# A change to a kernel

A Trainium2 kernel in raw Bass. Each change is traced through the code before it is run; then its result is given, and at the end why.

## The inputs

From the reference program:

~~~python
kernel_name = 'mk_audio_tower_d1_tok_audfeat1024_r4_b59509'
~~~

The reference program's inputs, by name, type and shape:

~~~text
x: float32 [64, 1, 750]
L0_tok_w1: float32 [32, 1, 15]
L0_tok_b1: float32 [32]
L0_tok_w2: float32 [64, 32, 7]
L0_tok_b2: float32 [64]
L0_tok_w3: float32 [256, 64, 9]
L0_tok_b3: float32 [256]
L0_tok_w4: float32 [256, 8, 3]
L0_tok_b4: float32 [256]
L0_tok_w5: float32 [256, 256, 1]
L0_tok_b5: float32 [256]
L0_tok_rope_freqs: float32 [8]
L0_tok_norm_w: float32 [256]
L0_attn_w_qkv: float32 [256, 3072]
L0_attn_w_out: float32 [1024, 256]
L0_attn_b_out: float32 [256]
L0_attn_ln_gamma: float32 [256]
L0_attn_ln_beta: float32 [256]
L0_ffn_Wg: float32 [256, 8]
L0_ffn_W1: float32 [8, 256, 512]
L0_ffn_W2: float32 [8, 512, 256]
~~~

## The kernel

This version passes the check below. Parts that the changes do not touch are left out, as marked.

~~~python
from contextlib import ExitStack
import concourse.bass as bass
from concourse import mybir
F32 = mybir.dt.float32
F32R = mybir.dt.float32r
BF16 = mybir.dt.bfloat16
ALU = mybir.AluOpType
ACT = mybir.ActivationFunctionType
AX = mybir.AxisListType
P = 128
CLIPS = 64
FRAMES = 5
DIM = 256
KC = DIM // P
HEADS, HEAD_DIM = 32, 32
INNER = HEADS * HEAD_DIM
HC = INNER // P
EXPERTS, HIDDEN = 8, 512
HK = HIDDEN // P
Q4 = 4
GROUP_CLIPS = 6
GT = GROUP_CLIPS * FRAMES
GROUPS = -(-CLIPS // GROUP_CLIPS)
STACKS = -(-GROUPS // Q4)
SLOTS = STACKS * P
TOK = GROUPS * GT
FULL_GROUPS = CLIPS // GROUP_CLIPS
REST_CLIPS = CLIPS - FULL_GROUPS * GROUP_CLIPS
C1, K1, S1, PAD1 = 32, 15, 8, 7
PER = 4
WINDOW = S1 * (PER - 1) + K1
WINDOW_ROWS = 64
L1 = 94
BLOCKS = 24
C2, K2, PAD2 = 64, 7, 3
L2 = 24
C3, K3, S3, PAD3 = 256, 9, 5, 4
PAIRS = (K3 + 1) // 2
H2_COLS = PAD3 + L2 + 1
BANK = 512
C1_STEP = BANK // CLIPS
C_PARTS = BLOCKS // C1_STEP
PAIR_COUNT = HC // 2
UNITS = STACKS * PAIR_COUNT
DEPTH = 3
SCOLS = 2 * GT
PROJ_BANK = 4
SHARED_PV = 3
OUT_BANK = (7, 3, 0)
TURN_BANK = (7, 7, 7)
UP_BANK = (1, 2, 3, 0)
WARM = (5, 3, 20, 4, 0, 0)
POOL_STORES = (1, 3, 5)
RAW_SLOTS, SPLIT_SLOTS = 4, 3
ECOLS = KC * HIDDEN + HK * DIM
PIECES = 4
PIECE = ECOLS // PIECES
SCALE = float(HEAD_DIM) ** -0.5
PI = 3.14159265358979
TWO_PI_HI, TWO_PI_MID, TWO_PI_LO = 6.28125, 1.9353071693331003e-03, 1.025271e-11
ROUNDER = 12582912.0
LN_EPS, RMS_EPS, ATT_EPS, TOP_EPS = 1e-5, 1e-8, 1e-6, 1e-8
COL_B1, COL_B2, COL_B3, COL_B4, COL_FRAME, COL_FREQ, COL_PHASE, COL_SIGN, SMALL = 0, 1, 2, 4, 6, 7, 39, 71, 103
ROW_NORM, ROW_BOUT, ROW_GAMMA, ROW_BETA, ROW_B5, ROWS = range(6)
def unit_of(u):
    s, p = divmod(u, PAIR_COUNT)
    return s, p, min(Q4, GROUPS - Q4 * s)
def pv_bank(u):
    return 0 if u < SHARED_PV or u == UNITS - 2 else PROJ_BANK
def build(nc, xw, small, w2, w3, w45, rows, consts, w_qkv, w_out, W1, W2, out):
    with ExitStack() as ctx:
        def sb(name, shape, dt=F32, life=ctx):
            return life.enter_context(nc.sbuf_tensor(name, shape, dt))
        def sem(name):
            return ctx.enter_context(nc.semaphore(name))
        with ExitStack() as conv:
            xw_s = sb("xw_s", [WINDOW_ROWS, P + BLOCKS * CLIPS], life=conv)
            w2_s = sb("w2_s", [P, 2, C2], life=conv)
            w3_s = sb("w3_s", [P, PAIRS, C3], life=conv)
            w45_s = sb("w45_s", [P, KC * 3 * P + KC * DIM], life=conv)
            h1 = sb("h1", [P, (BLOCKS + 1) * CLIPS], life=conv)
            h2 = sb("h2", [P, H2_COLS, CLIPS], life=conv)
            h3 = sb("h3", [P, KC, FRAMES + 2, CLIPS], life=conv)
            h4 = sb("h4", [P, KC, SLOTS], life=conv)
        raw = sb("raw", [P, RAW_SLOTS, ECOLS])
        w4_s = w45_s[:, 0:KC * 3 * P].rearrange("p (m j o) -> p m j o", m=KC, j=3)
        w5_s = w45_s[:, KC * 3 * P:].rearrange("p (k o) -> p k o", k=KC)
        sb("conv_rest", [P, 1280])
        with ExitStack() as early:
            qkv_raw = sb("qkv_raw", [P, KC, 3 * INNER], life=early)
        att_hi = sb("att_hi", [P, HC, SLOTS], F32R)
        att_lo = sb("att_lo", [P, HC, SLOTS], F32R)
        with ExitStack() as early:
            qkv_hi = sb("qkv_hi", [P, KC, 3 * INNER], F32R, life=early)
            qkv_lo = sb("qkv_lo", [P, KC, 3 * INNER], F32R, life=early)
        exp_hi = sb("exp_hi", [P, SPLIT_SLOTS, ECOLS], F32R)
        exp_lo = sb("exp_lo", [P, SPLIT_SLOTS, ECOLS], F32R)
        with ExitStack() as early:
            qT = sb("qT", [P, HC, TOK], life=early)
            kT = sb("kT", [P, HC, TOK], life=early)
            v_s = sb("v_s", [P, STACKS, INNER], life=early)
        hid_hi = sb("hid_hi", [P, 2 * HK, SLOTS], F32R)
        hid_lo = sb("hid_lo", [P, 2 * HK, SLOTS], F32R)
# ... lines 104 to 107 left out
        wout_lo = sb("wout_lo", [P, HC, DIM], F32R)
        small_s = sb("small_s", [P, SMALL])
        ones_s = sb("ones_s", [1, P])
        rows_s = sb("rows_s", [P, ROWS, DIM])
# ... lines 112 to 139 left out
        gate_lo = sb("gate_lo", [P, KC, EXPERTS], F32R)
        zeros = sb("zeros", [P, BANK], BF16)
        logit = sb("logit", [P, STACKS, EXPERTS])
        gmax = sb("gmax", [P, STACKS])
        gsum = sb("gsum", [P, STACKS])
        gprob = sb("gprob", [P, STACKS, 16])
        gtop = sb("gtop", [P, STACKS, 8])
        gfind = sb("gfind", [P, STACKS, 8])
        gleft = sb("gleft", [P, STACKS, 16])
        comb = sb("comb", [P, STACKS, EXPERTS])
        ps = ctx.enter_context(nc.psum_tensor("ps", [P, 8, BANK], F32))
        ld_x = [sem(f"ld_x{c}") for c in range(C_PARTS)]
        ld_small, ld_w2, ld_w3, ld_w45 = sem("ld_small"), sem("ld_w2"), sem("ld_w3"), sem("ld_w45")
        ld_rows, ld_consts = sem("ld_rows"), sem("ld_consts")
        ld_qkv = [sem(f"ld_qkv{i}") for i in range(6)]
        ld_raw = [sem(f"ld_raw{i}") for i in range(RAW_SLOTS)]
        pad_zero, end_zero = sem("pad_zero"), sem("end_zero")
        const_ready, prob_zero = sem("const_ready"), sem("prob_zero")
        conv1_mm, conv1_act = sem("conv1_mm"), sem("conv1_act")
        conv2_mm, conv2_act, conv2_up = sem("conv2_mm"), sem("conv2_act"), sem("conv2_up")
        conv3_mm, conv3_act = sem("conv3_mm"), sem("conv3_act")
        conv4_mm, conv4_act = sem("conv4_mm"), sem("conv4_act")
        conv5_mm, conv5_act = sem("conv5_mm"), sem("conv5_act")
        angle, sines, table_ready = sem("angle"), sem("sines"), sem("table_ready")
        gate_split, zeros_ready = sem("gate_split"), sem("zeros_ready")
        rope_part, rope_y = sem("rope_part"), sem("rope_y")
        squares, rstd_var = sem("squares"), sem("rstd_var")
        root = [sem(f"root{i}") for i in range(4)]
        stat_ready = [None] + [sem(f"stat_ready{i}") for i in range(1, 4)]
        mv_ready = [None] + [sem(f"mv_ready{i}") for i in range(1, 4)]
        h_ready = sem("h_ready")
        xn_ready, xT_mm, xT_high, xT_low = sem("xn_ready"), sem("xT_mm"), sem("xT_high"), sem("xT_low")
        raw_low_pool = sem("raw_low_pool")
        qkv_high, qkv_low, qkv_low_pool = sem("qkv_high"), sem("qkv_low"), sem("qkv_low_pool")
        proj_mm, proj_out = sem("proj_mm"), sem("proj_out")
# ... lines 175 to 184 left out
        def v(s, *halves):
            return ("project", [("v", s, half) for half in halves])
        def qk(p, first=0, end=4):
            return ("project", [(kind, hc) for hc in (2 * p, 2 * p + 1) for kind in "qk"][first:end])
        plan = [v(0, 0), ("turn 1", 1), v(0, 1), ("turn 1", 2), qk(0),
                ("scores", 0), qk(1),
# ... lines 191 to 203 left out
        items = [it for what, some in plan if what == "project" for it in some]
        item_at = {it: i for i, it in enumerate(items)}
        def done_before(kind, step):
            return sum(what == kind for what, _ in plan[:plan.index(step)])
        piece_order = [4, 5, 0, 2, 1, 3]
        DVE_LOW = 4
        def piece_of(it):
            if it[0] == "v":
                return 4 + it[2]
            return (0 if it[0] == "q" else 2) + it[1] // 4
        split_after = {u: [] for u in range(UNITS)}
        for n in range(PIECES * (1 + SPLIT_SLOTS)):
            split_after[n if n < PIECES else PIECES + 1 + (n - PIECES) // 2].append(divmod(n, PIECES))
        def for_pool(j, piece):
            return 1 <= j <= SPLIT_SLOTS and piece % 2 == 1
        def low_count(j, pieces, of_pool):
            order = [divmod(n, PIECES) for n in range(PIECES * j + pieces)]
            return sum(for_pool(*it) == of_pool for it in order)
        def steps_of(u):
            at = plan.index(("scores", u))
            end = plan.index(("scores", u + 1)) if u + 1 < UNITS else len(plan)
            return plan[at + 1:end]
        def moving(x, kc, first=0, end=GROUPS):
            return x[:, kc, :].rearrange("p (g t) -> p g t", t=32)[:, first:end, 0:GT]
        def down_at(e, s):
            if e == EXPERTS - 1:
                return ps[:, (6, 7, 0)[s], 0:DIM]
            return ps[:, 4 + 2 * (e % 2) + s // 2, DIM * (s % 2):DIM * (s % 2) + DIM]
        def pads(x):
            g = x.rearrange("p n (g t) -> p n g t", t=32)
            return g[:, :, 0:GROUPS, GT:], g[:, :, GROUPS, :]
        def product(pe, dst, pairs, start=True):
            for i, ((w_hi, w_lo), (x_hi, x_lo)) in enumerate(pairs):
                pe.matmul(dst, w_hi, x_hi, start=(start and i == 0), stop=False)
                pe.matmul(dst, w_hi, x_lo, start=False, stop=False)
                last = pe.matmul(dst, w_lo, x_hi, start=False, stop=(i == len(pairs) - 1))
            return last
        def att_copy(dst, u):
            s, p, quads = unit_of(u)
            base = pv_bank(u)
            d = dst[:, 2 * p:2 * p + 2, P * s:P * (s + 1)].rearrange("p c (q i) -> p q c i", q=Q4)
            a = ps[:, base:base + Q4, 0:SCOLS].rearrange("p q (c t) -> p q c t", t=GT)
            return d[:, 0:quads, :, 0:GT], a[:, 0:quads]
# ... lines 247 to 249 left out
        def _(sp):
            for c in range(C_PARTS):
                a = slice(P + BANK * c if c else 0, P + BANK * (c + 1))
                sp.dma_start(xw_s[:, a], xw[:, a]).then_inc(ld_x[c], 16)
                if c == 0:
                    sp.dma_start(small_s[:], small).then_inc(ld_small, 16)
            sp.dma_start(w2_s[:], w2).then_inc(ld_w2, 16)
            sp.dma_start(w3_s[:], w3).then_inc(ld_w3, 16)
            qkv_v = w_qkv.rearrange("(k p) n -> p k n", p=P)
            def load_qkv(some):
                for i in some:
                    a = slice(BANK * i, BANK * (i + 1))
                    sp.dma_start(qkv_raw[:, :, a], qkv_v[:, :, a]).then_inc(ld_qkv[i], 16)
            load_qkv(piece_order[0:2])
            sp.dma_start(w45_s[:], w45).then_inc(ld_w45, 16)
            sp.dma_start(rows_s[:].rearrange("p a b -> p (a b)"), rows.broadcast_to([P, ROWS * DIM])).then_inc(ld_rows, 16)
            load_qkv(piece_order[2:6])
            sp.dma_start(consts_s[:], consts).then_inc(ld_consts, 16)
            sp.wait_ge(conv5_mm, STACKS)
            for j in range(EXPERTS + 1):
                slot = j % RAW_SLOTS
                if j >= RAW_SLOTS:
                    sp.wait_ge(raw_high, PIECES * (j - RAW_SLOTS + 1))
                    sp.wait_ge(raw_low, low_count(j - RAW_SLOTS, PIECES, False))
                    if j > RAW_SLOTS:
                        sp.wait_ge(raw_low_pool, low_count(j - RAW_SLOTS, PIECES, True))
                if j == 0:
                    sp.dma_start(raw[:, slot, :].rearrange("p (k d) -> p k d", k=HC),
                                 w_out.rearrange("(k p) d -> p k d", p=P)).then_inc(ld_raw[slot], 32)
                    continue
                e = j - 1
                sp.dma_start(raw[:, slot, 0:KC * HIDDEN].rearrange("p (k n) -> p k n", k=KC),
                             W1[e].rearrange("(k p) n -> p k n", p=P)).then_inc(ld_raw[slot], 16)
                sp.dma_start(raw[:, slot, KC * HIDDEN:].rearrange("p (k n) -> p k n", k=HK),
                             W2[e].rearrange("(k p) n -> p k n", p=P)).then_inc(ld_raw[slot], 16)
            for g in range(GROUPS):
                s, q = divmod(g, Q4)
                if g in POOL_STORES:
                    continue
                sp.wait_ge(mixed, STACKS * (EXPERTS - 1) + s + 1)
                n = min(GT, CLIPS * FRAMES - GT * g)
                sp.dma_start(out_rows[GT * g:GT * g + n, :], h[32 * q:32 * q + n, s, :]).then_inc(stored, 16)
            by_pool = len(POOL_STORES)
            sp.wait_ge(stored, 16 * (GROUPS - by_pool))
            sp.wait_ge(stored_pool, 16 * by_pool)
        @block.tensor
        def _(pe):
            def keep_warm(n, bank, columns=BANK):
                for _ in range(n):
                    pe.matmul(ps[:, bank, 0:columns], zeros[:, 0:P], zeros[:, 0:columns], start=True, stop=True)
            pe.wait_ge(zeros_ready, 1)
            keep_warm(WARM[0], 7)
            for c in range(C_PARTS):
                pe.wait_ge(ld_x[c], 16)
                pe.matmul(ps[:, c, :], xw_s[:, 0:P], xw_s[:, P + BANK * c:P + BANK * (c + 1)], start=True, stop=True)\
                  .then_inc(conv1_mm, 1)
            pe.wait_ge(ld_w2, 16)
            pe.wait_ge(pad_zero, 1)
            pe.wait_ge(end_zero, 1)
            for c in range(C_PARTS):
                pe.wait_ge(conv1_act, c + 1)
                for b in range(2):
                    at = (C1_STEP * c + b) * CLIPS
                    mm = pe.matmul(ps[0:C2, 3 + c, :], w2_s[:, b, :], h1[:, at:at + BANK], start=(b == 0), stop=(b == 1))
                mm.then_inc(conv2_mm, 1)
            keep_warm(WARM[1], 7)
            pe.wait_ge(ld_w3, 16)
            pe.wait_ge(pad_zero, 3)
            pe.wait_ge(conv2_act, C_PARTS)
            pe.wait_ge(conv2_up, C_PARTS)
            for m in range(KC):
                for j in range(PAIRS):
                    k = P if 2 * j + 1 < K3 else C2
                    x = h2[0:k, 2 * j:2 * j + S3 * (FRAMES - 1) + 1:S3, :]
                    mm = pe.matmul(ps[:, 6 + m, 0:FRAMES * CLIPS], w3_s[0:k, j, P * m:P * (m + 1)], x,
                                   start=(j == 0), stop=(j == PAIRS - 1))
                mm.then_inc(conv3_mm, 1)
            pe.wait_ge(ld_w45, 16)
            for m in range(KC):
                pe.wait_ge(conv3_act, m + 1)
                for j in range(3):
                    mm = pe.matmul(ps[:, m, 0:FRAMES * CLIPS], w4_s[:, m, j, :], h3[:, m, j:j + FRAMES, :],
                                   start=(j == 0), stop=(j == 2))
                mm.then_inc(conv4_mm, 1)
            pe.wait_ge(const_ready, 1)
            pe.wait_ge(ld_rows, 16)
            for s in range(STACKS):
                pe.matmul(ps[:, 2 + s, 0:DIM], ones_s[:], rows_s[0:1, ROW_B5, :], start=True, stop=False)
            pe.wait_ge(conv4_act, KC)
            for s in range(STACKS):
                for k in range(KC):
                    mm = pe.matmul(ps[:, 2 + s, 0:DIM], h4[:, k, P * s:P * (s + 1)], w5_s[:, k, :],
                                   start=False, stop=(k == KC - 1))
                mm.then_inc(conv5_mm, 1)
            def turn(n, s, bank):
                pe.wait_ge(xn_ready, STACKS * n + s + 1)
                for k in range(KC):
                    mm = pe.transpose(ps[:, bank, P * k:P * (k + 1)], xn[:, s, P * k:P * (k + 1)], ident_s)
                mm.then_inc(xT_mm, 1)
            def split_ready(n):
                pe.wait_ge(xT_high, n)
                pe.wait_ge(xT_low, n)
            def project(some):
                for it in some:
                    i = item_at[it]
                    piece = piece_order.index(piece_of(it)) + 1
                    pe.wait_ge(qkv_high, piece)
                    if piece <= DVE_LOW:
                        pe.wait_ge(qkv_low, piece)
                    else:
                        pe.wait_ge(qkv_low_pool, piece - DVE_LOW)
                    if i >= 4:
                        pe.wait_ge(proj_out, i - 3)
                    bank = PROJ_BANK + i % 4
                    if it[0] == "v":
                        _, s, half = it
                        at = 2 * INNER + half * BANK
                        mm = product(pe, ps[:, bank, :],
                                     [((xT_hi[:, k, P * s:P * (s + 1)], xT_lo[:, k, P * s:P * (s + 1)]),
                                       (qkv_hi[:, k, at:at + BANK], qkv_lo[:, k, at:at + BANK])) for k in range(KC)])
                    else:
                        at = (0 if it[0] == "q" else INNER) + it[1] * P
                        mm = product(pe, ps[:, bank, 0:TOK],
                                     [((qkv_hi[:, k, at:at + P], qkv_lo[:, k, at:at + P]),
                                       (moving(xT_hi, k), moving(xT_lo, k))) for k in range(KC)])
                    mm.then_inc(proj_mm, 1)
            def scores(u):
                s, p, quads = unit_of(u)
# ... lines 378 to 388 left out
                for hcl in range(2):
                    for q in range(quads):
                        g = Q4 * s + q
                        for b in range(Q4):
                            rows_ = slice(32 * b, 32 * b + 32)
                            mm = pe.matmul(ps[32 * q:32 * q + GT, b, GT * hcl:GT * (hcl + 1)],
                                           qT[rows_, 2 * p + hcl, GT * g:GT * (g + 1)],
                                           kT[rows_, 2 * p + hcl, GT * g:GT * (g + 1)],
                                           start=False, stop=True, skip_group_check=True)
                mm.then_inc(score_mm, 1)
            def pv(u):
                s, p, quads = unit_of(u)
# ... lines 401 to 411 left out
                else:
                    pe.wait_ge(att_high, u if u < UNITS - 2 else u - 1)
                    pe.wait_ge(att_low, u if u < UNITS - 2 else u - 1)
                base = pv_bank(u)
                for hcl in range(2):
                    for b in range(Q4):
                        head = 4 * (2 * p + hcl) + b
                        for q in range(quads):
                            mm = pe.matmul(ps[32 * b:32 * b + 32, base + q, GT * hcl:GT * (hcl + 1)],
                                           v_s[32 * q:32 * q + GT, s, 32 * head:32 * head + 32],
                                           probT[32 * q:32 * q + GT, u % DEPTH, 2 * b + hcl, 0:GT],
                                           start=True, stop=True)
                mm.then_inc(pv_mm, 1)
            def out_project(s):
                pe.wait_ge(att_high, PAIR_COUNT * (s + 1))
# ... lines 427 to 446 left out
            for what, arg in plan:
# ... lines 448 to 469 left out
                elif what == "warm":
                    pe.wait_ge(out_read, outs)
                    keep_warm(arg, 7)
            def up(e, first=0, end=GROUPS):
                pe.wait_ge(raw_high, PIECES * (e + 1) + PIECES // 2)
                pe.wait_ge(raw_low, low_count(e + 1, PIECES // 2, False))
# ... lines 476 to 478 left out
                for m in range(HK):
# ... lines 480 to 485 left out
                    for k in range(KC):
                        at = k * HIDDEN + P * m
                        x = [t[:, k, 32 * first:] if last else moving(t, k, first, end) for t in (xT_hi, xT_lo)]
                        pairs.append(((exp_hi[:, slot, at:at + P], exp_lo[:, slot, at:at + P]), x))
                    mm = product(pe, ps[:, UP_BANK[n % 4], GT * first:GT * first + P if last else GT * end], pairs)
                    if end == GROUPS:
                        mm.then_inc(up_mm, 1)
            def gate(s):
                a = slice(P * s, P * (s + 1))
                product(pe, ps[:, 6, EXPERTS * s:EXPERTS * (s + 1)],
                        [((xT_hi[:, k, a], xT_lo[:, k, a]), (gate_hi[:, k, :], gate_lo[:, k, :]))
                         for k in range(KC)]).then_inc(gate_mm, 1)
            def down(e):
# ... lines 499 to 506 left out
                for s in range(STACKS):
                    pairs = []
                    for k in range(HK):
                        at = KC * HIDDEN + k * DIM
                        n = HK * (e % 2) + k
                        pairs.append(((hid_hi[:, n, P * s:P * (s + 1)], hid_lo[:, n, P * s:P * (s + 1)]),
                                      (exp_hi[:, slot, at:at + DIM], exp_lo[:, slot, at:at + DIM])))
                    product(pe, down_at(e, s), pairs).then_inc(down_mm, 1)
            split_ready(STACKS + 2)
# ... lines 516 to 530 left out
                down(e)
        @block.scalar
        def _(act):
            b1 = small_s[:, COL_B1:COL_B1 + 1]
            act.wait_ge(ld_small, 16)
            for c in range(C_PARTS):
                act.wait_ge(conv1_mm, c + 1)
                at, n = (C1_STEP * c + 1) * CLIPS, BANK
                if c == C_PARTS - 1:
                    n = BANK - CLIPS
                    act.activation(h1[0:64, at + n:at + BANK], ps[0:64, c, n:BANK], ACT.Gelu, bias=b1[0:64, :])
                act.activation(h1[:, at:at + n], ps[:, c, 0:n], ACT.Gelu, bias=b1).then_inc(conv1_act, 1)
            act.wait_ge(pad_zero, 2)
            for c in range(C_PARTS):
                act.wait_ge(conv2_mm, c + 1)
                at = PAD3 + C1_STEP * c
                act.activation(h2[0:C2, at:at + C1_STEP, :].rearrange("p a b -> p (a b)"), ps[0:C2, 3 + c, :], ACT.Gelu,
                               bias=small_s[0:C2, COL_B2:COL_B2 + 1]).then_inc(conv2_act, 1)
            act.wait_ge(angle, 8)
            act.activation(table[:], ang[:, 5, :], ACT.Sin).then_inc(sines, 1)
            for m in range(KC):
                act.wait_ge(conv3_mm, m + 1)
                act.activation(h3[:, m, 1:1 + FRAMES, :].rearrange("p a b -> p (a b)"), ps[:, 6 + m, 0:FRAMES * CLIPS],
                               ACT.Gelu, bias=small_s[:, COL_B3 + m:COL_B3 + m + 1]).then_inc(conv3_act, 1)
            act.wait_ge(pad_zero, 4)
            for m in range(KC):
                act.wait_ge(conv4_mm, m + 1)
                bias = small_s[:, COL_B4 + m:COL_B4 + m + 1]
                src = ps[:, m, 0:FRAMES * CLIPS].rearrange("p (t b) -> p b t", t=FRAMES)
                dst = h4[:, m, :].rearrange("p (g i) -> p g i", i=32)
                full = FULL_GROUPS * GROUP_CLIPS
                act.activation(dst[:, 0:FULL_GROUPS, 0:GT].rearrange("p g (b t) -> p g b t", t=FRAMES),
                               src[:, 0:full, :].rearrange("p (g b) t -> p g b t", b=GROUP_CLIPS), ACT.Gelu, bias=bias)
                act.activation(dst[:, FULL_GROUPS, 0:REST_CLIPS * FRAMES].rearrange("p (b t) -> p b t", t=FRAMES),
                               src[:, full:CLIPS, :], ACT.Gelu, bias=bias).then_inc(conv4_act, 1)
            for s in range(STACKS):
                act.wait_ge(conv5_mm, s + 1)
                act.activation(x5[:, s, :], ps[:, 2 + s, 0:DIM], ACT.Gelu).then_inc(conv5_act, 1)
            for s in range(STACKS):
                act.wait_ge(rope_y, s + 1)
                act.activation(xn[:, s, :], ropa[:, s, :], ACT.Square, accum_out=ssq[:, s:s + 1]).then_inc(squares, 1)
            def turned(n, s, bank):
                act.wait_ge(xT_mm, STACKS * n + s + 1)
                src = ps[:, bank, 0:KC * P].rearrange("p (k i) -> p k i", k=KC)
                act.activation(xT_hi[:, :, P * s:P * (s + 1)], src, ACT.Copy).then_inc(xT_high, 1)
            def copy_out(some):
                for it in some:
                    i = item_at[it]
                    act.wait_ge(proj_mm, i + 1)
                    bank = PROJ_BANK + i % 4
                    if it[0] == "v":
                        dst, src = v_s[:, it[1], BANK * it[2]:BANK * (it[2] + 1)], ps[:, bank, :]
                    else:
                        dst, src = (qT if it[0] == "q" else kT)[:, it[1], :], ps[:, bank, 0:TOK]
                    act.activation(dst, src, ACT.Copy).then_inc(proj_out, 1)
            def exponentials(u):
                act.wait_ge(s_shift, u + 1)
                e = prob[:, u % DEPTH, :, 0:GT]
                act.activation(e, e, ACT.Exp, scale=SCALE).then_inc(s_exp, 1)
            def attended(u):
                act.wait_ge(pv_mm, u + 1)
                if u == 0:
                    act.wait_ge(att_zero, 1)
                dst, src = att_copy(att_hi, u)
                act.activation(dst, src, ACT.Copy).then_inc(att_high, 1)
            def split(j, piece):
                act.wait_ge(ld_raw[j % RAW_SLOTS], 32 * (j // RAW_SLOTS + 1))
                if j >= 1:
                    if j <= SPLIT_SLOTS:
                        act.wait_ge(proj_mm, len(items))
                    else:
                        act.wait_ge(down_mm, STACKS * (j - SPLIT_SLOTS))
                a = slice(PIECE * piece, PIECE * (piece + 1))
                dst = wout_hi[:].rearrange("p k d -> p (k d)") if j == 0 else exp_hi[:, (j - 1) % SPLIT_SLOTS, :]
                act.activation(dst[:, a], raw[:, j % RAW_SLOTS, a], ACT.Copy).then_inc(raw_high, 1)
            def follow(steps):
                for what, arg in steps:
                    if what == "project":
                        copy_out(arg)
                    elif what == "turn 1":
                        turned(0, arg, arg)
                    elif what == "pv":
                        attended(arg)
                    elif what == "turn 2":
                        turned(1, arg, TURN_BANK[arg])
# ... lines 616 to 623 left out
            for e in range(EXPERTS):
                for m in range(HK):
                    n = HK * e + m
                    act.wait_ge(up_mm, n + 1)
                    if n >= 2:
                        act.wait_ge(sq_done, n - 1)
                        act.wait_ge(hid_high, n - 1)
                    ahead = TOK if e else 2 * Q4 * GT
                    if e == 0:
                        act.activation(relu[:, n % 2, ahead:].rearrange("p (g t) -> p g t", t=GT),
# ... lines 634 to 638 left out
                        act.wait_ge(down_mm, STACKS * (e - 1))
                    if n == 0:
                        act.wait_ge(pad_zero, 5)
                    dst = hid_hi[:, n % (2 * HK), :].rearrange("p (g t) -> p g t", t=32)[:, 0:GROUPS, 0:GT]
                    act.activation(dst, relu[:, n % 2, :].rearrange("p (g t) -> p g t", t=GT), ACT.Square)\
                       .then_inc(hid_high, 1)
                if e == 0:
                    act.wait_ge(g_step, 3)
                    act.activation(logit[:], logit[:], ACT.Exp).then_inc(g_exp, 1)
                if e >= 1 and e + 3 <= EXPERTS:
                    for piece in range(PIECES):
                        split(e + 3, piece)
        @block.gpsimd
        def _(pool):
            pool.memset(h1[:, 0:CLIPS], 0.0).then_inc(pad_zero, 1)
            pool.memset(h2[:, 0:PAD3, :], 0.0)
            pool.memset(h2[:, PAD3 + L2 - 1:, :], 0.0).then_inc(pad_zero, 1)
            pool.memset(h3[:, :, 0:FRAMES + 2:FRAMES + 1, :], 0.0).then_inc(pad_zero, 1)
            pool.memset(h4[:], 0.0).then_inc(pad_zero, 1)
            pool.memset(ones_s[:], 1.0).then_inc(const_ready, 1)
            pool.memset(power[:], -0.5)
            pool.memset(gprob[:], -1.0)
            pool.memset(gfind[:], -1.0)
            pool.memset(prob[:], 0.0).then_inc(prob_zero, 1)
            for n, i in list(enumerate(piece_order))[DVE_LOW:]:
                a = slice(BANK * i, BANK * (i + 1))
                pool.wait_ge(qkv_high, n + 1)
                pool.tensor_tensor(qkv_lo[:, :, a], qkv_raw[:, :, a], qkv_hi[:, :, a].bitcast(F32), ALU.subtract)\
                    .then_inc(qkv_low_pool, 1)
            n_root = [0]
            def inverse_root(kind, s, src, scale, eps):
                pool.tensor_scalar(var[:, kind, s:s + 1], src, scale, eps, ALU.mult, ALU.add).then_inc(rstd_var, 1)
                n_root[0] += 1
                pool.wait_ge(rstd_var, n_root[0])
                pool.tensor_tensor(rstd[:, kind, s:s + 1], var[:, kind, s:s + 1], power[:, 0:1], ALU.pow)\
                    .then_inc(root[kind], 1)
            def rms_root(s):
                pool.wait_ge(squares, s + 1)
                inverse_root(0, s, ssq[:, s:s + 1], 1.0 / DIM, RMS_EPS)
            def ln_root(kind, s):
                pool.wait_ge(mv_ready[kind], s + 1)
                inverse_root(kind, s, mv[:, kind - 1, s, 1:2], 1.0, ATT_EPS if kind == 2 else LN_EPS)
            rms_root(0)
            rms_root(1)
# ... lines 683 to 688 left out
            pool.tensor_copy(maskk_s[:], maskk_f).then_inc(const_ready, 1)
            pool.wait_ge(qkv_low, DVE_LOW)
            pool.wait_ge(qkv_low_pool, len(piece_order) - DVE_LOW)
            for x in (att_hi, att_lo):
                for pad in pads(x[:].bitcast(F32)):
# ... lines 694 to 697 left out
            def normed(u):
                pool.wait_ge(s_inv, u + 1)
                e = prob[:, u % DEPTH, :, 0:GT]
                pool.tensor_tensor(e, e, ssum[:, u % DEPTH, :, None].broadcast_to([P, Q4 * 2, GT]), ALU.mult)\
                    .then_inc(s_norm, 1)
            def split(j, piece):
                a = slice(PIECE * piece, PIECE * (piece + 1))
                slot = (j - 1) % SPLIT_SLOTS
                pool.wait_ge(raw_high, PIECES * j + piece + 1)
                pool.tensor_tensor(exp_lo[:, slot, a], raw[:, j % RAW_SLOTS, a], exp_hi[:, slot, a].bitcast(F32),
                                   ALU.subtract).then_inc(raw_low_pool, 1)
            for u in range(UNITS):
# ... lines 710 to 714 left out
                for what, arg in steps_of(u):
# ... lines 716 to 721 left out
                    elif what == "clear":
                        pool.wait_ge(pv_mm, UNITS)
                        for x in (hid_hi, hid_lo):
                            for pad in pads(x[:].bitcast(F32)):
                                ms = pool.memset(pad, 0.0)
                        ms.then_inc(pad_zero, 1)
            ln_root(2, 2)
            ln_root(3, 2)
# ... lines 730 to 734 left out
            for g in range(GROUPS):
                s, q = divmod(g, Q4)
                if g in POOL_STORES:
                    pool.wait_ge(mixed, STACKS * (EXPERTS - 1) + s + 1)
                    n = min(GT, CLIPS * FRAMES - GT * g)
                    pool.dma_start(out_rows[GT * g:GT * g + n, :], h[32 * q:32 * q + n, s, :]).then_inc(stored_pool, 16)
        @block.vector
        def _(dve):
            dve.memset(zeros[:], 0.0).then_inc(zeros_ready, 1)
            dve.memset(h1[64:P, BLOCKS * CLIPS:], 0.0).then_inc(end_zero, 1)
            dve.wait_ge(ld_small, 16)
            phase = small_s[:, COL_PHASE:COL_PHASE + 32]
            n_angle = [0]
            def angle_step(ins):
                n_angle[0] += 1
                ins.then_inc(angle, 1)
                dve.wait_ge(angle, n_angle[0])
            angle_step(dve.tensor_scalar(ang[:, 0, :], small_s[:, COL_FREQ:COL_FREQ + 32], small_s[:, COL_FRAME:COL_FRAME + 1], None, ALU.mult))
            angle_step(dve.tensor_tensor(ang[:, 1, :], ang[:, 0, :], phase, ALU.add))
            angle_step(dve.tensor_scalar(ang[:, 2, :], ang[:, 1, :], 1.0 / (2 * PI), ROUNDER, ALU.mult, ALU.add))
            angle_step(dve.tensor_scalar(ang[:, 2, :], ang[:, 2, :], ROUNDER, None, ALU.subtract))
            angle_step(dve.scalar_tensor_tensor(out=ang[:, 3, :], in0=ang[:, 2, :], scalar=-TWO_PI_HI, in1=ang[:, 0, :],
                                                op0=ALU.mult, op1=ALU.add))
            angle_step(dve.scalar_tensor_tensor(out=ang[:, 4, :], in0=ang[:, 2, :], scalar=-TWO_PI_MID, in1=ang[:, 3, :],
                                                op0=ALU.mult, op1=ALU.add))
            angle_step(dve.tensor_tensor(ang[:, 3, :], ang[:, 4, :], phase, ALU.add))
            angle_step(dve.tensor_scalar(ang[:, 5, :], ang[:, 3, :], 3.1415925, -3.1415925, ALU.min, ALU.max))
            def round_qkv(n):
                a = slice(BANK * piece_order[n], BANK * (piece_order[n] + 1))
                dve.wait_ge(ld_qkv[piece_order[n]], 16)
                dve.tensor_copy(qkv_hi[:, :, a], qkv_raw[:, :, a]).then_inc(qkv_high, 1)
            def rest_qkv(n):
                a = slice(BANK * piece_order[n], BANK * (piece_order[n] + 1))
                dve.wait_ge(qkv_high, n + 1)
                dve.tensor_tensor(qkv_lo[:, :, a], qkv_raw[:, :, a], qkv_hi[:, :, a].bitcast(F32), ALU.subtract)\
                   .then_inc(qkv_low, 1)
            def up_half(c):
                dve.wait_ge(conv2_act, c + 1)
                at = PAD3 + C1_STEP * c
                dve.tensor_copy(h2[C2:P, at - 1:at - 1 + C1_STEP, :], h2[0:C2, at:at + C1_STEP, :]).then_inc(conv2_up, 1)
            dve.wait_ge(pad_zero, 2)
            round_qkv(0)
            up_half(0)
            rest_qkv(0)
            up_half(1)
            round_qkv(1)
            up_half(2)
            rest_qkv(1)
            for n in (2, 3):
                round_qkv(n)
                rest_qkv(n)
            dve.wait_ge(sines, 1)
            dve.tensor_tensor(table[:], table[:], small_s[:, COL_SIGN:COL_SIGN + 32], ALU.mult).then_inc(table_ready, 1)
            for n in (4, 5):
                round_qkv(n)
            cos_b, sin_b = (table[:, None, i:i + 16].broadcast_to([P, 16, 16]) for i in (0, 16))
            dve.wait_ge(table_ready, 1)
            def rope_products(s):
                dve.wait_ge(conv5_act, s + 1)
                x, a, b = (t[:, s, :].rearrange("p (h d) -> p h d", d=16) for t in (x5, ropa, ropb))
                dve.tensor_tensor(a, x, cos_b, ALU.mult).then_inc(rope_part, 1)
                for i in range(2):
                    dve.tensor_tensor(b[:, :, i::2], x[:, :, 1 - i::2], sin_b[:, :, i::2], ALU.mult).then_inc(rope_part, 1)
            def rope_sum(s):
                dve.wait_ge(rope_part, 3 * (s + 1))
                dve.tensor_tensor(ropa[:, s, :], ropa[:, s, :], ropb[:, s, :], ALU.add).then_inc(rope_y, 1)
            def rms(s):
                dve.wait_ge(rope_y, s + 1)
                dve.wait_ge(root[0], s + 1)
                dve.scalar_tensor_tensor(out=h[:, s, :], in0=ropa[:, s, :], scalar=rstd[:, 0, s:s + 1],
                                         in1=rows_s[:, ROW_NORM, :], op0=ALU.mult, op1=ALU.mult).then_inc(h_ready, 1)
            def moments(kind, s, src, ready, count):
                dve.wait_ge(ready, count)
                dve.bn_stats(stats[:, s, :], src[:, s, :]).then_inc(stat_ready[kind], 1)
                dve.wait_ge(stat_ready[kind], s + 1)
                dve.bn_aggr(mv[:, kind - 1, s, :], stats[:, s, :]).then_inc(mv_ready[kind], 1)
            def normalize(kind, s):
                dve.wait_ge(root[kind], s + 1)
                dve.wait_ge(mv_ready[kind], s + 1)
                dve.tensor_scalar(xn[:, s, :], h[:, s, :], mv[:, kind - 1, s, 0:1], rstd[:, kind, s:s + 1],
                                  ALU.subtract, ALU.mult).then_inc(xn_ready, 1)
            def turned(n, s, bank):
                dve.wait_ge(xT_high, STACKS * n + s + 1)
                a = slice(P * s, P * (s + 1))
                src = ps[:, bank, 0:KC * P].rearrange("p (k i) -> p k i", k=KC)
                dve.tensor_tensor(xT_lo[:, :, a], src, xT_hi[:, :, a].bitcast(F32), ALU.subtract).then_inc(xT_low, 1)
# ... lines 821 to 841 left out
            def top(u):
                dve.wait_ge(score_mm, u + 1)
                src = ps[:, 0:Q4, 0:SCOLS].rearrange("p b (c t) -> p b c t", t=GT)
                dve.tensor_reduce(smax[:, u % DEPTH].rearrange("p (b c) -> p b c", b=Q4), src, AX.X, ALU.max).then_inc(s_max, 1)
            def shift(u):
                dve.wait_ge(s_max, u + 1)
                if u == 0:
                    dve.wait_ge(prob_zero, 1)
                if u >= DEPTH:
                    dve.wait_ge(s_turn, u - DEPTH + 1)
                src = ps[:, 0:Q4, 0:SCOLS].rearrange("p b (c t) -> p b c t", t=GT)
                m = smax[:, u % DEPTH].rearrange("p (b c) -> p b c", b=Q4)
                dst = prob[:, u % DEPTH].rearrange("p (b c) t -> p b c t", b=Q4)[:, :, :, 0:GT]
                dve.tensor_tensor(dst, src, m[:, :, :, None].broadcast_to([P, Q4, 2, GT]), ALU.subtract).then_inc(s_shift, 1)
            def sums(u):
                dve.wait_ge(s_exp, u + 1)
                dve.tensor_reduce(ssum[:, u % DEPTH], prob[:, u % DEPTH, :, 0:GT], AX.X, ALU.add).then_inc(s_sum, 1)
            def inverse(u):
                dve.wait_ge(s_sum, u + 1)
                dve.reciprocal(ssum[:, u % DEPTH], ssum[:, u % DEPTH]).then_inc(s_inv, 1)
            def turn_probs(u):
                dve.wait_ge(s_norm, u + 1)
                if u >= DEPTH:
                    dve.wait_ge(pv_mm, u - DEPTH + 1)
                dve.transpose(probT[:, u % DEPTH].rearrange("p c t -> p (c t)"),
                              prob[:, u % DEPTH].rearrange("p c t -> p (c t)")).then_inc(s_turn, 1)
            def attended(u):
                dve.wait_ge(att_high, u + 1)
                (dst, src), (hi, _) = att_copy(att_lo, u), att_copy(att_hi, u)
                dve.tensor_tensor(dst, src, hi.bitcast(F32), ALU.subtract).then_inc(att_low, 1)
            def split(j, piece):
                dve.wait_ge(raw_high, PIECES * j + piece + 1)
                a = slice(PIECE * piece, PIECE * (piece + 1))
                if j == 0:
                    dst, hi = wout_lo[:].rearrange("p k d -> p (k d)"), wout_hi[:].rearrange("p k d -> p (k d)")
                else:
                    dst, hi = exp_lo[:, (j - 1) % SPLIT_SLOTS, :], exp_hi[:, (j - 1) % SPLIT_SLOTS, :]
                dve.tensor_tensor(dst[:, a], raw[:, j % RAW_SLOTS, a], hi[:, a].bitcast(F32), ALU.subtract)\
                   .then_inc(raw_low, 1)
            def centred(s):
                out_s = ps[:, OUT_BANK[s], 0:DIM]
                dve.wait_ge(out_mm, s + 1)
                dve.bn_stats(stats[:, s, :], out_s).then_inc(stat_ready[2], 1)
                dve.wait_ge(stat_ready[2], s + 1)
                dve.bn_aggr(mv[:, 1, s, :], stats[:, s, :]).then_inc(mv_ready[2], 1)
                dve.wait_ge(mv_ready[2], s + 1)
                dve.scalar_tensor_tensor(out=ropa[:, s, :], in0=out_s, scalar=mv[:, 1, s, 0:1],
                                         in1=rows_s[:, ROW_GAMMA, :], op0=ALU.subtract, op1=ALU.mult).then_inc(out_read, 1)
            def residual(s):
                dve.wait_ge(out_read, s + 1)
                dve.wait_ge(root[2], s + 1)
                dve.wait_ge(hb_ready, s + 1)
                dve.scalar_tensor_tensor(out=h[:, s, :], in0=ropa[:, s, :], scalar=rstd[:, 2, s:s + 1],
                                         in1=hb[:, s, :], op0=ALU.mult, op1=ALU.add).then_inc(h_ready, 1)
                moments(3, s, h, h_ready, STACKS + s + 1)
# ... lines 897 to 927 left out
                def step(ins):
                    n_gate[0] += 1
                    ins.then_inc(g_step, 1)
                    dve.wait_ge(g_step, n_gate[0])
                def wide(x):
                    return x[:, :, None].broadcast_to([P, STACKS, EXPERTS])
# ... lines 934 to 953 left out
            def low_parts(e):
                for m in range(HK):
                    n = HK * e + m
                    dve.wait_ge(sq_done, n + 1)
                    dve.wait_ge(hid_high, n + 1)
                    if n == 0:
                        dve.wait_ge(pad_zero, 5)
                    hi, lo = (x[:, n % (2 * HK), :].rearrange("p (g t) -> p g t", t=32)[:, 0:GROUPS, 0:GT]
                              for x in (hid_hi, hid_lo))
                    dve.tensor_tensor(lo, sq[:, n % 2, :].rearrange("p (g t) -> p g t", t=GT), hi.bitcast(F32),
                                      ALU.subtract).then_inc(hid_low, 1)
            def mix(e):
                for s in range(STACKS):
                    dve.wait_ge(down_mm, STACKS * e + (s if e == EXPERTS - 1 else max(s, 1)) + 1)
                    if e:
                        dve.wait_ge(mixed, STACKS * (e - 1) + s + 1)
                    dve.scalar_tensor_tensor(out=h[:, s, :], in0=down_at(e, s), scalar=comb[:, s, e:e + 1], in1=h[:, s, :],
                                             op0=ALU.mult, op1=ALU.add).then_inc(mixed, 1)
# ... lines 972 to 981 left out
_OUT = ((CLIPS, FRAMES, DIM), "float32")
def kernel(**inputs):
    import numpy as np
    import concourse.bacc as bacc
    from concourse.bass_utils import run_bass_kernel_spmd
    a = {k: np.ascontiguousarray(v) for k, v in inputs.items()}
    f = np.float32
    arrays = {}
    x = a["x"][:, 0, :]
    padded = np.zeros((CLIPS, PER * S1 * (BLOCKS - 1) + WINDOW + PAD1), f)
    padded[:, PAD1:PAD1 + x.shape[1]] = x
    windows = np.stack([padded[:, PER * S1 * w:PER * S1 * w + WINDOW].T for w in range(BLOCKS)], 1)
    w = np.zeros((WINDOW, PER, C1), f)
    for i in range(PER):
        w[S1 * i:S1 * i + K1, i, :] = a["L0_tok_w1"][:, 0, :].T
    arrays["xw"] = np.zeros((WINDOW_ROWS, P + BLOCKS * CLIPS), f)
    arrays["xw"][:WINDOW] = np.concatenate([w.reshape(WINDOW, P), windows.reshape(WINDOW, BLOCKS * CLIPS)], 1)
    slot = np.arange(P)
    small = np.zeros((P, SMALL), f)
    small[:, COL_FRAME] = slot % 32 % FRAMES
    small[:, COL_PHASE:COL_PHASE + 16] = PI / 2
    small[:, COL_SIGN:COL_SIGN + 32] = np.concatenate([np.ones(16, f), np.tile(np.array([-1.0, 1.0], f), 8)])
    mask_q, mask_k = np.zeros((P, P), f), np.zeros((P, SCOLS), f)
    for b in range(Q4):
        for c in range(GROUP_CLIPS):
            mask_q[32 * b + c] = (slot % 32 < GT) & (slot % 32 // FRAMES == c)
            mask_k[32 * b + c] = np.where(np.arange(SCOLS) % GT // FRAMES == c, 0.0, -2.0 ** 100)
    small[:, COL_B1] = np.tile(a["L0_tok_b1"], PER)
    small[:C2, COL_B2] = a["L0_tok_b2"]
    small[:, COL_B3:COL_B3 + 2] = a["L0_tok_b3"].reshape(KC, P).T
    small[:, COL_B4:COL_B4 + 2] = a["L0_tok_b4"].reshape(KC, P).T
    small[:, COL_FREQ:COL_FREQ + 32] = np.tile(np.repeat(a["L0_tok_rope_freqs"], 2), 2)
    arrays["small"] = small
    w = np.zeros((2, PER, C1, C2), f)
    for j in range(K2):
        at = PER - PAD2 + j
        w[at // PER, at % PER] = a["L0_tok_w2"][:, :, j].T
    arrays["w2"] = w.reshape(2, P, C2).transpose(1, 0, 2)
    w = np.zeros((2 * PAIRS, C2, C3), f)
    w[:K3] = a["L0_tok_w3"].transpose(2, 1, 0)
    arrays["w3"] = w.reshape(PAIRS, P, C3).transpose(1, 0, 2)
    w = np.zeros((P, KC, 3, P), f)
    per_group = a["L0_tok_w4"].shape[1]
    for o in range(DIM):
        first = o % P // per_group * per_group
        w[first:first + per_group, o // P, :, o % P] = a["L0_tok_w4"][o]
    w5 = a["L0_tok_w5"][:, :, 0].T.reshape(KC, P, DIM).transpose(1, 0, 2)
    arrays["w45"] = np.concatenate([w.reshape(P, -1), w5.reshape(P, -1)], 1)
    arrays["rows"] = np.concatenate([a[k] for k in ("L0_tok_norm_w", "L0_attn_b_out", "L0_attn_ln_gamma",
                                                    "L0_attn_ln_beta", "L0_tok_b5")]).reshape(1, ROWS * DIM)
    gate = a["L0_ffn_Wg"].reshape(KC, P, EXPERTS).transpose(1, 0, 2).reshape(P, -1)
    arrays["consts"] = np.concatenate([np.eye(P, dtype=f), mask_q, mask_k, gate], 1)
    arrays["w_qkv"] = a["L0_attn_w_qkv"]
    arrays["w_out"] = a["L0_attn_w_out"]
    arrays["W1"] = a["L0_ffn_W1"]
    arrays["W2"] = a["L0_ffn_W2"]
    nc = bacc.Bacc("TRN2", target_bir_lowering=False, num_devices=1)
    sent, args = {}, []
    for name, value in arrays.items():
        sent[f"in_{name}"] = np.ascontiguousarray(value)
        args.append(nc.dram_tensor(f"in_{name}", value.shape, mybir.dt.from_np(value.dtype), kind="ExternalInput").ap())
    out = nc.dram_tensor("out_tokens", _OUT[0], mybir.dt.from_np(np.dtype(_OUT[1])), kind="ExternalOutput").ap()
# ... lines 1044 to 1046 left out
~~~

## The check

Each version is built for the chip and then run in the instruction-level simulator with its race detector on. The run must end, and the outputs must be finite and agree with the reference within bounds. A version can fail by a data race, a semaphore race, a deadlock, NaN or inf, wrong values, a read of memory that it has not written, or a refusal by the build. The simulator fills memory that was never written with NaN and refuses most reads of bytes that still belong to an earlier tile. The race detector takes semaphore waits and drains, with what follows from them, as order. Queue order serves between TensorE's matmuls and transposes, except in the row-tile case below; on another engine it does not order a compute instruction's write after an earlier compute instruction's read, whatever the distance. It also counts as data races, when nothing orders them, two engines on one PSUM bank and 32-partition quadrant, reads included; two matmuls from different row tiles of one tiling mode into one bank and quadrant; and two Pool instructions in which different Q7 cores both read or both write the same 16 partitions, the cores being counted from each operand's start partition. A wait on an engine's compute instruction covers its earlier compute instructions. Most reads of SBUF or PSUM bytes last written under another tensor's name are refused, padding included.

## Change 1, to the kernel above

~~~diff
--- before.py
+++ after.py
@@ -29,14 +29,14 @@
 C1, K1, S1, PAD1 = 32, 15, 8, 7
 PER = 4
 WINDOW = S1 * (PER - 1) + K1
-WINDOW_ROWS = 64
 L1 = 94
 BLOCKS = 24
 C2, K2, PAD2 = 64, 7, 3
 L2 = 24
 C3, K3, S3, PAD3 = 256, 9, 5, 4
 PAIRS = (K3 + 1) // 2
-H2_COLS = PAD3 + L2 + 1
+H2_COLS = (PAD3 + L2) // 2 + 1
+PARITIES = 2
 BANK = 512
 C1_STEP = BANK // CLIPS
 C_PARTS = BLOCKS // C1_STEP
@@ -74,9 +74,9 @@
         def sem(name):
             return ctx.enter_context(nc.semaphore(name))
         with ExitStack() as conv:
-            xw_s = sb("xw_s", [WINDOW_ROWS, P + BLOCKS * CLIPS], life=conv)
-            w2_s = sb("w2_s", [P, 2, C2], life=conv)
-            w3_s = sb("w3_s", [P, PAIRS, C3], life=conv)
+            xw_s = sb("xw_s", [WINDOW, P + BLOCKS * CLIPS], life=conv)
+            w2_s = sb("w2_s", [P, 3, P], life=conv)
+            w3_s = sb("w3_s", [P, PARITIES, PAIRS, C3], life=conv)
             w45_s = sb("w45_s", [P, KC * 3 * P + KC * DIM], life=conv)
             h1 = sb("h1", [P, (BLOCKS + 1) * CLIPS], life=conv)
             h2 = sb("h2", [P, H2_COLS, CLIPS], life=conv)
@@ -85,7 +85,7 @@
         raw = sb("raw", [P, RAW_SLOTS, ECOLS])
         w4_s = w45_s[:, 0:KC * 3 * P].rearrange("p (m j o) -> p m j o", m=KC, j=3)
         w5_s = w45_s[:, KC * 3 * P:].rearrange("p (k o) -> p k o", k=KC)
-        sb("conv_rest", [P, 1280])
+        sb("conv_rest", [P, 1920])
         with ExitStack() as early:
             qkv_raw = sb("qkv_raw", [P, KC, 3 * INNER], life=early)
         att_hi = sb("att_hi", [P, HC, SLOTS], F32R)
@@ -156,7 +156,7 @@
         pad_zero, end_zero = sem("pad_zero"), sem("end_zero")
         const_ready, prob_zero = sem("const_ready"), sem("prob_zero")
         conv1_mm, conv1_act = sem("conv1_mm"), sem("conv1_act")
-        conv2_mm, conv2_act, conv2_up = sem("conv2_mm"), sem("conv2_act"), sem("conv2_up")
+        conv2_mm, conv2_act = sem("conv2_mm"), sem("conv2_act")
         conv3_mm, conv3_act = sem("conv3_mm"), sem("conv3_act")
         conv4_mm, conv4_act = sem("conv4_mm"), sem("conv4_act")
         conv5_mm, conv5_act = sem("conv5_mm"), sem("conv5_act")
@@ -306,23 +306,28 @@
             pe.wait_ge(ld_w2, 16)
             pe.wait_ge(pad_zero, 1)
             pe.wait_ge(end_zero, 1)
+            h1_blocks = h1[:].rearrange("p (w b) -> p w b", b=CLIPS)
             for c in range(C_PARTS):
                 pe.wait_ge(conv1_act, c + 1)
-                for b in range(2):
-                    at = (C1_STEP * c + b) * CLIPS
-                    mm = pe.matmul(ps[0:C2, 3 + c, :], w2_s[:, b, :], h1[:, at:at + BANK], start=(b == 0), stop=(b == 1))
+                for b in range(3):
+                    at = C1_STEP * c + b
+                    mm = pe.matmul(ps[:, 3 + c, 0:BANK // 2], w2_s[:, b, :], h1_blocks[:, at:at + C1_STEP - 1:2, :],
+                                   start=(b == 0), stop=(b == 2))
                 mm.then_inc(conv2_mm, 1)
             keep_warm(WARM[1], 7)
             pe.wait_ge(ld_w3, 16)
             pe.wait_ge(pad_zero, 3)
             pe.wait_ge(conv2_act, C_PARTS)
-            pe.wait_ge(conv2_up, C_PARTS)
             for m in range(KC):
-                for j in range(PAIRS):
-                    k = P if 2 * j + 1 < K3 else C2
-                    x = h2[0:k, 2 * j:2 * j + S3 * (FRAMES - 1) + 1:S3, :]
-                    mm = pe.matmul(ps[:, 6 + m, 0:FRAMES * CLIPS], w3_s[0:k, j, P * m:P * (m + 1)], x,
-                                   start=(j == 0), stop=(j == PAIRS - 1))
+                dst = ps[:, 6 + m, 0:FRAMES * CLIPS].rearrange("p (t b) -> p t b", b=CLIPS)
+                for odd in range(PARITIES):
+                    for j in range(PAIRS):
+                        rows_ = slice(0, P if odd or j < PAIRS - 1 else C2)
+                        first = S3 * odd // 2 + j
+                        frames = FRAMES // 2 + 1 - odd
+                        mm = pe.matmul(dst[:, odd::2, :], w3_s[rows_, odd, j, P * m:P * (m + 1)],
+                                       h2[rows_, first:first + S3 * (frames - 1) + 1:S3, :],
+                                       start=(j == 0), stop=(j == PAIRS - 1))
                 mm.then_inc(conv3_mm, 1)
             pe.wait_ge(ld_w45, 16)
             for m in range(KC):
@@ -543,9 +548,9 @@
             act.wait_ge(pad_zero, 2)
             for c in range(C_PARTS):
                 act.wait_ge(conv2_mm, c + 1)
-                at = PAD3 + C1_STEP * c
-                act.activation(h2[0:C2, at:at + C1_STEP, :].rearrange("p a b -> p (a b)"), ps[0:C2, 3 + c, :], ACT.Gelu,
-                               bias=small_s[0:C2, COL_B2:COL_B2 + 1]).then_inc(conv2_act, 1)
+                at = (PAD3 + C1_STEP * c) // 2
+                act.activation(h2[:, at:at + C1_STEP // 2, :].rearrange("p a b -> p (a b)"), ps[:, 3 + c, 0:BANK // 2],
+                               ACT.Gelu, bias=small_s[:, COL_B2:COL_B2 + 1]).then_inc(conv2_act, 1)
             act.wait_ge(angle, 8)
             act.activation(table[:], ang[:, 5, :], ACT.Sin).then_inc(sines, 1)
             for m in range(KC):
@@ -651,8 +656,8 @@
         @block.gpsimd
         def _(pool):
             pool.memset(h1[:, 0:CLIPS], 0.0).then_inc(pad_zero, 1)
-            pool.memset(h2[:, 0:PAD3, :], 0.0)
-            pool.memset(h2[:, PAD3 + L2 - 1:, :], 0.0).then_inc(pad_zero, 1)
+            pool.memset(h2[:, 0:PAD3 // 2, :], 0.0)
+            pool.memset(h2[:, H2_COLS - 1:, :], 0.0).then_inc(pad_zero, 1)
             pool.memset(h3[:, :, 0:FRAMES + 2:FRAMES + 1, :], 0.0).then_inc(pad_zero, 1)
             pool.memset(h4[:], 0.0).then_inc(pad_zero, 1)
             pool.memset(ones_s[:], 1.0).then_inc(const_ready, 1)
@@ -768,19 +773,7 @@
                 dve.wait_ge(qkv_high, n + 1)
                 dve.tensor_tensor(qkv_lo[:, :, a], qkv_raw[:, :, a], qkv_hi[:, :, a].bitcast(F32), ALU.subtract)\
                    .then_inc(qkv_low, 1)
-            def up_half(c):
-                dve.wait_ge(conv2_act, c + 1)
-                at = PAD3 + C1_STEP * c
-                dve.tensor_copy(h2[C2:P, at - 1:at - 1 + C1_STEP, :], h2[0:C2, at:at + C1_STEP, :]).then_inc(conv2_up, 1)
-            dve.wait_ge(pad_zero, 2)
-            round_qkv(0)
-            up_half(0)
-            rest_qkv(0)
-            up_half(1)
-            round_qkv(1)
-            up_half(2)
-            rest_qkv(1)
-            for n in (2, 3):
+            for n in range(DVE_LOW):
                 round_qkv(n)
                 rest_qkv(n)
             dve.wait_ge(sines, 1)
@@ -994,8 +987,7 @@
     w = np.zeros((WINDOW, PER, C1), f)
     for i in range(PER):
         w[S1 * i:S1 * i + K1, i, :] = a["L0_tok_w1"][:, 0, :].T
-    arrays["xw"] = np.zeros((WINDOW_ROWS, P + BLOCKS * CLIPS), f)
-    arrays["xw"][:WINDOW] = np.concatenate([w.reshape(WINDOW, P), windows.reshape(WINDOW, BLOCKS * CLIPS)], 1)
+    arrays["xw"] = np.concatenate([w.reshape(WINDOW, P), windows.reshape(WINDOW, BLOCKS * CLIPS)], 1)
     slot = np.arange(P)
     small = np.zeros((P, SMALL), f)
     small[:, COL_FRAME] = slot % 32 % FRAMES
@@ -1007,19 +999,21 @@
             mask_q[32 * b + c] = (slot % 32 < GT) & (slot % 32 // FRAMES == c)
             mask_k[32 * b + c] = np.where(np.arange(SCOLS) % GT // FRAMES == c, 0.0, -2.0 ** 100)
     small[:, COL_B1] = np.tile(a["L0_tok_b1"], PER)
-    small[:C2, COL_B2] = a["L0_tok_b2"]
+    small[:, COL_B2] = np.tile(a["L0_tok_b2"], 2)
     small[:, COL_B3:COL_B3 + 2] = a["L0_tok_b3"].reshape(KC, P).T
     small[:, COL_B4:COL_B4 + 2] = a["L0_tok_b4"].reshape(KC, P).T
     small[:, COL_FREQ:COL_FREQ + 32] = np.tile(np.repeat(a["L0_tok_rope_freqs"], 2), 2)
     arrays["small"] = small
-    w = np.zeros((2, PER, C1, C2), f)
-    for j in range(K2):
-        at = PER - PAD2 + j
-        w[at // PER, at % PER] = a["L0_tok_w2"][:, :, j].T
-    arrays["w2"] = w.reshape(2, P, C2).transpose(1, 0, 2)
-    w = np.zeros((2 * PAIRS, C2, C3), f)
-    w[:K3] = a["L0_tok_w3"].transpose(2, 1, 0)
-    arrays["w3"] = w.reshape(PAIRS, P, C3).transpose(1, 0, 2)
+    w = np.zeros((3, PER, C1, 2, C2), f)
+    for second in range(2):
+        for j in range(K2):
+            at = PER * (1 + second) - PAD2 + j
+            w[at // PER, at % PER, :, second] = a["L0_tok_w2"][:, :, j].T
+    arrays["w2"] = w.reshape(3, P, P).transpose(1, 0, 2)
+    w = np.zeros((PARITIES, 2 * PAIRS, C2, C3), f)
+    for odd in range(PARITIES):
+        w[odd, odd:odd + K3] = a["L0_tok_w3"].transpose(2, 1, 0)
+    arrays["w3"] = w.reshape(PARITIES, PAIRS, P, C3).transpose(2, 0, 1, 3)
     w = np.zeros((P, KC, 3, P), f)
     per_group = a["L0_tok_w4"].shape[1]
     for o in range(DIM):
~~~

### Trace

1. The hunks, in order.
- Constants: `WINDOW_ROWS` goes; `H2_COLS` = 28 // 2 + 1 = 15; `PARITIES` = 2.
- Shapes: `xw_s` [39, 1664], `w2_s` [128, 3, 128], `w3_s` [128, 2, 5, 256], `h2` [128, 15, 64].
- `conv_rest` 1280 → 1920 columns.
- Semaphore `conv2_up` goes.
- PE: conv2 is three matmuls into `ps[:, 3 + c, 0:256]`; conv3 is two groups per bank 6 + m.
- ACT: the conv2 Gelu writes 4 columns of `h2`, 128 partitions.
- Pool: the two `h2` memsets change range.
- DVE: `up_half` and `dve.wait_ge(pad_zero, 2)` go.
- Host: `xw` has 39 rows; `COL_B2` is tiled; `w2`, `w3` are repacked.

2. Does the SBUF overlay keep its alignment? The conv scope is released and reused by `raw` and `conv_rest`; `qkv_raw` follows and is loaded while conv runs. Columns per partition before: 1664 + 128 + 1280 + 1280 + 1600 + 29·64 (1856) + 896 + 768 = 9472; `raw` 4·2048 = 8192, plus 1280 = 9472. After: 1664 + 384 + 2560 + 1280 + 1600 + 960 + 896 + 768 = 10112; 8192 + 1920 = 10112. `qkv_raw` still starts just past `h4`. `raw` is loaded after `sp.wait_ge(conv5_mm, STACKS)`, which follows every conv read of those bytes through the PE and ACT chain. Growth is 2560 bytes; the total cannot be formed, lines 104–107 and 112–139 being left out.

3. Conv1 with K = 39. Both operands start at partition 0 and all 39 rows are written by the `ld_x[c]` DMAs. The dropped rows were zeros, so values hold. The Trainium skill does not say how a 39-row operand is tiled. The neighbours: `keep_warm` writes bank 7, conv1 banks 0–2, one bank per matmul, so no two row tiles meet in a bank.

4. Does conv2 read `h1` that is ordered? ACT trip c writes from `at = (8c + 1)·64` for 512 columns: blocks 1–8, 9–16, 17–24. PE reads `at:at + 7:2` with `at = 8c + b`. c = 0: b = 0 gives 0, 2, 4, 6; b = 1 gives 1, 3, 5, 7; b = 2 gives 2, 4, 6, 8. c = 1 reaches 16; c = 2, b = 2 gives 18, 20, 22, 24, slice end 25 = `BLOCKS + 1`. The highest block 8c + 8 is covered by `pe.wait_ge(conv1_act, c + 1)`, block 0 by `pad_zero` ≥ 1, the upper half of block 24 by `end_zero`. Moving size 4·64 = 256 matches `0:BANK // 2`. Ordered and in bounds.

5. Conv2 values. Stored block w holds conv1 positions 4(w − 1) + i. Output column n of trip c has base block W = 8c + 2n. Tap index `at = 4(1 + second) − 3 + j` lands in block W + at // 4, position 4W − 4 + at = 4(W + second) − 3 + j. That is output position W + second, stride 4, pad 3. `second` = 0 spans at 1–7, `second` = 1 spans 5–11, inside 3·4. The reshape gives K = (PER, C1), M = (second, C2): even positions on partitions 0–63, odd on 64–127, and the bias is tiled to match. Correct.

6. `h2` layout. ACT writes `at = (4 + 8c) // 2` = 2, 6, 10, four columns each: columns 2–13. Column u holds padded position 2u below and 2u + 1 above. Memsets cover 0–1 and 14, so all 15 columns are written. Memsets and ACT writes no longer overlap; PE waits `pad_zero` ≥ 3 and `conv2_act` ≥ 3.

7. The old memset began at column `PAD3 + L2 − 1` = 27. Was position 23 zero before? No: ACT trip 2 wrote lower columns 20–27 after `pad_zero` ≥ 2, overwriting the lower half of column 27; only the shifted upper copy (padded 28) stayed zero. The new column 13 upper holds position 23, and column 14 is padded 28 and 29, both zero. Consistent with `L2` = 24.

8. Conv3 indices. Frame t reads padded 5t + tap. odd = 0: frames = 3, columns j, j + 5, j + 10; frame 2r needs 10r + 2j + h = column 5r + j. j = 4 reads 4, 9, 14, lower half only (tap 8). odd = 1: first = 5 // 2 + j = 2 + j, frames = 2, columns 2 + j, 7 + j. Padded 2(2 + j + 5r) + h = 5(2r + 1) + (2j + h − 1), and `w[odd, odd:odd + K3]` puts tap 2j + h − 1 at index 2j + h, with index 0 zero, multiplying finite data. `dst[:, 0::2]` is 3·64 and `dst[:, 1::2]` 2·64 columns, matching the moving sizes. The steps stay within the bank row. Indices agree.

9. Two `start=True` groups in one bank: does the second spoil the first? The Trainium skill, PSUM — Partial Sum Buffer, states that a first matmul clears the written-bits of the whole bank, not the data, and that this harms a group still open. Group odd = 0 runs j = 0–4 to `stop` before odd = 1, j = 0 issues, and the Trainium skill, TensorE: Matmul & The Clock Gate, states that matmuls start and finish in program order. Frames 0, 2, 4 keep their sums; nothing accumulates there again. Group odd = 1 adds only on its own columns. ACT reads after `conv3_mm`, attached to the last matmul of odd = 1. The even frames survive.

10. The K = 64 matmul now sits mid-sequence, followed by a K = 128 one into the same bank. Is this a row-tile conflict? The check counts different row tiles of one tiling mode. The K = 64 operand starts at partition 0, and no 64-row matmul from partition 64 writes bank 6 + m; a full-height matmul is another tiling mode. No conflict under that wording. For m = 1, bank 7 follows `keep_warm` on PE in queue order.

11. PSUM between engines. PE writes bank 3 + c while ACT may read bank 2 + c or banks 0–2: different banks. Later PE writes to banks 2–4 follow `conv3_act`, which follows the ACT conv2 reads.

12. What did the removed DVE waits order? They were `pad_zero` ≥ 2 and `conv2_act` ≥ 1–3. The remaining DVE work writes `qkv_hi`, `qkv_lo`, outside the conv region by step 2, with waits `ld_qkv` and `qkv_high`. `qkv_high` still counts 1–4 then 5–6, `qkv_low` 1–4; for the first four, `rest_qkv(n)` waits `qkv_high` ≥ n + 1. Next come `sines` ≥ 1, an ACT instruction after the conv2 activations, and `conv5_act`, which restore both orderings transitively. PE lost `conv2_up`, which carried DVE's `angle` and `qkv` work; PE still waits `qkv_high` and `qkv_low` in `project`. Removing waits forms no cycle. Lines 821–841 are left out.

13. No fault follows from the printed lines. The riskiest new access is the second `start=(j == 0)` group in `ps[:, 6 + m]`, closed by `stop=(j == PAIRS - 1)` ending the even group before the `odd` loop advances. Remaining risks are a build refusal: 2560 more bytes against an unknown total, the strided PSUM output, or K = 39. The version is expected to pass.

Verdict before the run: it passes the check (chance of passing: 77 in 100).

### Result

The version passed the check.

## Why change 1 passed

A near version failed with a data race:

~~~text
PsumBankConflict: PSUM bank conflict (core 0): PE WRITE(ps) and the earlier PE WRITE(ps) both use PSUM bank 6, partitions 0-31, and nothing orders them: the earlier instruction is PE instruction #25 and engine PE is only synchronized with PE instructions through #17. PSUM collision: two Tensor Engine matmuls from different row tiles (stationary operands at SBUF partitions 0 and 64, tiling mode 64x128) write the same PSUM bank quadrant (partitions 0-127 and 0-127) without ordering. The PE array runs different row tiles of one tiling mode concurrently; on trn2 this is NRT error 1004 (PSUM_COLLISION) at 4 or more fp32 columns per matmul and silently wrong sums at 1-2 columns.
[cut]
~~~

From that version to this one:

~~~diff
--- before.py
+++ after.py
@@ -322,11 +322,11 @@
                 dst = ps[:, 6 + m, 0:FRAMES * CLIPS].rearrange("p (t b) -> p t b", b=CLIPS)
                 for odd in range(PARITIES):
-                    for n, j in enumerate((1, 2, 3, 4, 0) if odd else range(PAIRS)):
-                        rows_ = slice(0, C2) if (odd, j) == (0, PAIRS - 1) else slice(C2, P) if (odd, j) == (1, 0) else slice(0, P)
+                    for j in range(PAIRS):
+                        rows_ = slice(0, P if odd or j < PAIRS - 1 else C2)
                         first = S3 * odd // 2 + j
                         frames = FRAMES // 2 + 1 - odd
                         mm = pe.matmul(dst[:, odd::2, :], w3_s[rows_, odd, j, P * m:P * (m + 1)],
                                        h2[rows_, first:first + S3 * (frames - 1) + 1:S3, :],
-                                       start=(n == 0), stop=(n == PAIRS - 1))
+                                       start=(j == 0), stop=(j == PAIRS - 1))
                 mm.then_inc(conv3_mm, 1)
             pe.wait_ge(ld_w45, 16)
~~~

The most fragile place is conv3, where both parities write `ps[:, 6 + m]`. The deciding rule comes from the check and the message: matmuls from different row tiles of one tiling mode must not write one bank and quadrant unordered, and queue order does not serve there. The Trainium skill, PSUM — Partial Sum Buffer, states the row-tile rule and leaves the synchronization to software; that queue order does not serve comes from the check.

`rows_ = slice(0, P if odd or j < PAIRS - 1 else C2)` keeps it right. Each bank gets one 64-row matmul (odd = 0, j = 4), starting at partition 0. The odd j = 0 matmul runs all 128 rows; `w[odd, odd:odd + K3]` leaves its lower weights zero, and `h2` columns 2 and 7 are finite.

The near version took `slice(C2, P)` for `(odd, j) == (1, 0)`. The message names bank 6, "stationary operands at SBUF partitions 0 and 64, tiling mode 64x128": likely that matmul and the `slice(0, C2)` one. Ordering it last, `(1, 2, 3, 4, 0)`, put four full-height matmuls between them, which the checker did not count as order. The original kernel also had only `w3_s[0:k, ...]`.

That a 64-row matmul beside a 128-row one is safe on the chip is not run.

The trace in hindsight. Step 10 decided it: the 64-row operand starts at partition 0 and no 64-row matmul from partition 64 writes bank 6 + m. The near version's message confirms that risk. Steps 2, 8 and 9 closed the overlay, the indices and the second `start` group. 

Step 2 left the SBUF total open because of left-out lines, and step 12 rested partly on left-out DVE lines. Step 3 had no rule for 39 rows. The pass settles, for the build and simulator only, the 2560 extra bytes, the strided PSUM output and K = 39.

To carry over. When a change shortens a matmul's contraction to skip zero taps, list every short matmul into that PSUM bank with its start partition. Two of one tiling mode from different row tiles, here partitions 0 and 64, that write one quadrant of that bank need an order that TensorE's queue does not give.
